# A change to a kernel

A Trainium2 kernel in raw Bass. Each change is traced through the code before it is run; then its result is given, and at the end why.

## The inputs

From the reference program:

~~~python
kernel_name = 'mk_sandwich_d1_jaxref_r4_e9ebc0'
_drawn_inputs = setup_inputs
def setup_inputs(seed: int=0):
    np.random.seed(seed)
    _w = jnp.asarray
    def _L0_attn_setup():
        import jax, jax.numpy as jnp
        import numpy as np
        B, S, HIDDEN = (2, 512, 1024)
        TP = 2
        PART = HIDDEN // TP
        NUM_HEADS = 16 // TP
        HEAD_DIM = PART // NUM_HEADS
        MASKED_BIAS = -10000.0
        key = jax.random.key(seed)
        k_x, k_wq, k_bq, k_wo, k_bo = jax.random.split(key, 5)
        x = jax.random.normal(k_x, (B, S, HIDDEN), dtype=jnp.float32)
        w_qkv = jax.random.normal(k_wq, (3 * PART, HIDDEN), dtype=jnp.float32) * 0.02
        b_qkv = jax.random.normal(k_bq, (3 * PART,), dtype=jnp.float32) * 0.02
        w_o = jax.random.normal(k_wo, (HIDDEN, PART), dtype=jnp.float32) * 0.02
        b_o = jax.random.normal(k_bo, (HIDDEN,), dtype=jnp.float32) * 0.02
        return {'x': x, 'w_qkv': w_qkv, 'b_qkv': b_qkv, 'w_o': w_o, 'b_o': b_o}
    _L0_attn_in = _L0_attn_setup()
    def _L0_ffn_setup():
        import jax, jax.numpy as jnp
        import numpy as np
        RANKS = (8, 16, 32, 64)
        TOPK = 1
        SCALING = 1.0 / 4
        key = jax.random.key(seed)
        ks = jax.random.split(key, 7)
        D_IN, D_OUT, MAX_R, N_RANKS = (1024, 1024, 64, len(RANKS))
        B_, S_ = (4, 512)
        return {'hidden_states': jax.random.normal(ks[0], (B_, S_, D_IN), jnp.float32), 'W': jax.random.normal(ks[1], (D_OUT, D_IN), jnp.float32) * 0.02, 'b': jax.random.normal(ks[2], (D_OUT,), jnp.float32) * 0.02, 'A': jax.random.normal(ks[3], (MAX_R, D_IN), jnp.float32) * 0.02, 'B': jnp.zeros((D_OUT, MAX_R), jnp.float32) + jax.random.normal(ks[4], (D_OUT, MAX_R), jnp.float32) * 0.02, 'gate_w': jax.random.normal(ks[5], (N_RANKS, D_IN), jnp.float32) * 0.02, 'gate_b': jax.random.normal(ks[6], (N_RANKS,), jnp.float32) * 0.02}
    _L0_ffn_in = _L0_ffn_setup()
    _d = {'L0_attn_x': _L0_attn_in['x'], 'L0_attn_w_qkv': _L0_attn_in['w_qkv'], 'L0_attn_b_qkv': _L0_attn_in['b_qkv'], 'L0_attn_w_o': _L0_attn_in['w_o'], 'L0_attn_b_o': _L0_attn_in['b_o'], 'L0_ffn_W': _L0_ffn_in['W'], 'L0_ffn_b': _L0_ffn_in['b'], 'L0_ffn_A': _L0_ffn_in['A'], 'L0_ffn_B': _L0_ffn_in['B'], 'L0_ffn_gate_w': _L0_ffn_in['gate_w'], 'L0_ffn_gate_b': _L0_ffn_in['gate_b']}
    _x0 = _d['L0_attn_x']
    _d['L0_attn_x'] = jax.random.normal(jax.random.fold_in(jax.random.key(seed), 1), (8, 512, 1024), dtype=_x0.dtype)
    del _x0
    return _d
def setup_inputs(seed=0):
    import zlib
    import numpy as np
    out = dict(_drawn_inputs(seed))
    spreads = {}
    factors = {'L0_ffn_b': 3.238, 'L0_ffn_gate_b': 22.242}
    for name, (base, spread) in spreads.items():
        noise = np.random.default_rng([zlib.crc32(name.encode()), seed]).standard_normal(out[name].shape)
        drawn = base * np.exp(spread * noise) if base else spread * noise
        out[name] = jnp.asarray(drawn.astype(out[name].dtype))
    for name, factor in factors.items():
        out[name] = (out[name] * factor).astype(out[name].dtype)
    return out
~~~

## The kernel

This version passes the check below. Parts that the changes do not touch are left out, as marked.

~~~python
from collections import namedtuple
from contextlib import ExitStack
import concourse.bass as bass
from concourse import mybir
ALU = mybir.AluOpType
ACT = mybir.ActivationFunctionType
AX = mybir.AxisListType
F32 = mybir.dt.float32
F32R = mybir.dt.float32r
U32 = mybir.dt.uint32
P = 128
EPS = 1e-5
MASKED = -10000.0
Programs = namedtuple("Programs", "sync gpsimd vector scalar tensor last_transposes last_weights last_values last_low", defaults=(None,) * 4)
class Constants:
    def __init__(self, nc, ctx, NG, S):
# ... lines 17 to 22 stand in the diff
        self.vt = sb("vt", [P, S], F32)
class Output:
    AHEAD = 4
    def __init__(self, nc, ctx, whole, S, D, PART, R, NAG):
        def sb(name, shape, dt, c=ctx):
            return c.enter_context(nc.sbuf_tensor(name, shape, dt))
        def sem(name):
            return whole.enter_context(nc.semaphore(name))
        KD, KV = D // P, PART // P
        self.R, self.KV = R, KV
        self.woh = sb("woh", [P, KV, D], F32R)
        with ExitStack() as early:
            wo_raw = sb("wo_raw", [P, KV, D], F32, early)
        self.wol = sb("wol", [P, KV, D], F32R)
        self.vraw = sb("vraw", [P, 2, KV, P], F32)
        self.vh = sb("vh", [P, 2, KV, P], F32R)
        self.vl = sb("vl", [P, 2, KV, P], F32R)
        self.wagh = sb("wagh", [P, KD, NAG], F32R)
        self.bo_s = sb("bo_s", [P, D], F32)
        with ExitStack() as early:
            wag_raw = sb("wag_raw", [P, KD, NAG], F32, early)
            B_raw = sb("B_raw", [P, D], F32, early)
        self.wagl = sb("wagl", [P, KD, NAG], F32R)
        self.Bl = sb("Bl", [P, D], F32R)
# ... lines 47 to 55 stand in the diff
        self.x2Th = [sb("x2Th0", [P, KD, P], F32R)]
        self.x2Tl = [sb("x2Tl0", [P, KD, P], F32R)]
        self.x2n = sb("x2n", [P, D], F32)
        self.floats = 2 * KV * D + 6 * PART + 2 * KD * (2 * PART + S) + 6 * D
        self.stats = [small[:, 12 * c:12 * c + 12] for c in range(3)]
        row = [[36 + 5 * i + j for j in range(5)] for i in range(6)]
        self.mv = [small[:, r[0]:r[0] + 2] for r in row]
        self.var_eps = [small[:, r[2]:r[2] + 1] for r in row]
        self.rstd = [small[:, r[3]:r[3] + 1] for r in row]
        self.shift = [small[:, r[4]:r[4] + 1] for r in row]
        self.gb_s = small[:, 66:70]
# ... lines 67 to 84 left out
        self.x2n_ready = sem("x2n_ready")
        self.x2_full = sem("x2_full")
        self.x2_hi = sem("x2_hi")
        self.x2_lo = sem("x2_lo")
# ... lines 89 to 96 left out
def attention_phase(nc, whole, x, wqkvT, bqk, bv, valsT, wl_late, vals_stored, ps_o, C, W, woT, bo, wagT, BT, gb):
    NB, S, D = x.shape
    E = wqkvT.shape[1]
    PART = E // 3
# ... lines 101 to 103 left out
    KD = D // P
# ... lines 105 to 107 left out
    PT_N = 1280
    PT_GROUP = [(0, 512), (512, 512), (1024, 256)]
    PT_BLOCKS = [(i, j, PT_OFF[j] + (i - j) * P) for j in range(NT) for i in range(j, NT)]
    S_OFF = {3: 0, 2: 512, 0: 896, 1: 1024}
# ... lines 112 to 141 left out
    with ExitStack() as ctx:
        def sb(name, shape, dt, c=ctx):
            return c.enter_context(nc.sbuf_tensor(name, shape, dt))
        def sem(name):
            return whole.enter_context(nc.semaphore(name))
        wh_v = sb("wh_v", [P, KD, PART], F32R)
        wl_v = sb("wl_v", [P, KEPT, PART], F32R)
        with ExitStack() as shared:
            x3 = sb("x3", [P, 2, PART], F32, shared)
        wl_v_late = sb("wl_v_late", [P, KD - KEPT, PART], F32R)
        xs = sb("xs", [P, 3, D], F32)
        wh = sb("wh", [P, KD, 2 * PART], F32R)
        wl = sb("wl", [P, KD, 2 * PART], F32R)
        xTh = sb("xTh", [P, KD, S], F32R)
        xTl = sb("xTl", [P, KD, S], F32R)
        kst, qst = [], []
        for i in range(2):
            kst.append(sb(f"kst{i}", [P, 2, 2, S], F32R))
            qst.append(sb(f"qst{i}", [P, 2, S], F32R))
        RAW = 5
        with ExitStack() as early:
            raw = sb("raw", [P, RAW, 2 * PART], F32, early)
        v = sb("v", [P, NT, NH, 2 * HD], F32R)
        PT = sb("PT", [P, ROOM * P], F32R)
        ones = sb("ones", [P, 2], F32R)
        pr = sb("pr", [P, 2, PT_N], F32)
        maskf = sb("maskf", [P, P], F32)
        masked = sb("masked", [P, 1], F32)
        cnt = sb("cnt", [P, 4], F32)
        bqk_s = sb("bqk_s", [P, 2 * NPAIR], F32)
# ... lines 172 to 183 left out
        cw = sb("cw", [P, 2, 4], F32)
# ... lines 185 to 195 stand in the diff
        w_hi = sem("w_hi")
# ... lines 197 to 202 left out
        xn_ready = sem("xn_ready")
# ... lines 204 to 246 left out
        def blocks(first, *steps):
            whole_room = PT[:, :]
            return bass.AP(tensor=whole_room.tensor, offset=first * P,
# ... lines 250 to 256 left out
        W_SPREAD = blocks(0, (W_STEP, 3))
        W_DIAGONAL = PT[:, DIAGONAL_AT * P:(DIAGONAL_AT + 3) * P]
        xf = x.rearrange("b s d -> (b s) d")
        vf = valsT.rearrange("b c t -> (b c) t")
        ident, mhalf, eps, vt = C.ident, C.mhalf, C.eps, C.vt
        W_CHUNKS = [[k] for k in range(KD)] + [[k, k + 1] for k in range(0, KD, 2)]
        def wh_chunk(n):
            ks = W_CHUNKS[n]
            return wh[:, ks[0], :] if len(ks) == 1 else wh_v[:, ks[0]:ks[0] + 2, :]
# ... lines 266 to 274 left out
        def x_half(t, b, g):
            cols = slice(g * PART, (g + 1) * PART)
            if t < 3:
                return xs[:, t, cols]
            return x3[:, g, :]
        def x_tile(t, b):
            if t < 3:
                return xs[:, t, :].rearrange("p (g c) -> p g c", g=2)
            return x3[:, :, :]
        def x_turned(t, b, g):
            return x_half(t, b, g).rearrange("p (k t) -> p k t", k=4)
        def x_place(xT, t, g):
            return xT[:, 4 * g:4 * g + 4, t * P:(t + 1) * P]
        def x0_bank(t, g):
            if t == 1:
                return ps_v if g else ps_s[:, 1024:1536]
            return ps_t[g] if t == 2 else ps_s[:, 512 * g:512 * g + 512]
        X_BANK = {(0, 0): 1, (0, 1): 1, (1, 0): 0, (1, 1): 0, (2, 1): 1, (3, 0): 1, (3, 1): 1}
        def x_bank(t, g):
            return ps_s[:, 0:512] if (t, g) == (2, 0) else ps_j[X_BANK[t, g]]
        def k_bank(p, b):
            return ps_t[0] if p == 1 and isinstance(b, int) and b == 0 else ps_j[0]
        def q_bank(p, b):
            return ps_t[1] if p == 1 and isinstance(b, int) and b == 0 else ps_j[1]
# ... lines 299 to 303 left out
        def sync(sp):
            def load_x(t, b):
                sp.dma_start(x_tile(t, b), xf[bass.ds(b * S + t * P, P), :].rearrange("p (g c) -> p g c", g=2))\
                    .then_inc(x_landed[t], 16)
            def dup_k(p, b):
# ... lines 309 to 314 stand in the diff
            def load_next(n):
# ... lines 316 to 322 left out
            def load_vals(n):
                sp.dma_start(W.vraw[:, n % 2, :, :], vals_tile(valsT, 0, n)).then_inc(W.v_landed[n % 2], 16)
            def body(b):
# ... lines 326 to 328 left out
                for h in range(SLOTS):
# ... lines 330 to 335 stand in the diff
                        dup_k((h - 7) // 2, b + 1)
                    if h >= 2:
# ... lines 338 to 341 left out
            def last_body(b):
# ... lines 343 to 353 left out
                sp.dma_start(W.bo_s[:, :], bo.partition_broadcast(P)).then_inc(W.bo_landed, 16)
# ... lines 355 to 366 left out
                sp.dma_start(W.xs[0][:, :], xf[0:P, :]).then_inc(W.x_landed[0], 16)
# ... lines 368 to 374 left out
                sp.dma_start(W.xs[0][:, :], xf[P:2 * P, :]).then_inc(W.x_landed[0], 16)
# ... lines 376 to 406 left out
        def gpsimd(pool):
            def layernorm(t, b):
                n, q = 4 * b + t, t
                pool.wait_ge(mv_ready, n + 1)
                pool.tensor_tensor(var_eps[:, q:q + 1], mv[:, q, 1:2], eps[:, :], ALU.add).then_inc(ve_done, 1)
# ... lines 412 to 418 left out
                at = x_tile(t, b)
                pool.tensor_scalar(at, at, nmean[:, q:q + 1], rstd[:, q:q + 1], ALU.add, ALU.mult)\
                    .then_inc(xn_ready, 1)
# ... lines 422 to 438 left out
            def normalise(h, b):
                H, q = 8 * b + h, h % 2
                for i in range(NT):
                    at = pr[:, q, S_OFF[i]:S_OFF[i] + (i + 1) * P]
# ... lines 443 to 482 left out
            def tile_residual(n):
                pool.wait_ge(W.x_landed[0], 16 * (n + 1))
                for half in range(2):
                    pool.wait_ge(W.z_done, 2 + 2 * n + half + 1)
                    cols = slice(PART * half, PART * half + PART)
                    pool.tensor_tensor(W.x1[n][:, cols], W.xs[0][:, cols], W.z[:, cols], ALU.add).then_inc(W.x1_done, 1)
            def last_body(b):
                turns = ((W.z_done, 2), (W.zf_done, 2), (W.out_done, 2), (W.x2_full, 2), (W.x1_done, 2),
                         (W.out_stored[0], 16), (W.out_stored[1], 16), (W.f_done, 3))
                for at, (done, turn) in enumerate(turns):
                    pool.memset(hold[:, 5 + at:6 + at], 0.0).then_inc(done, turn)
# ... lines 494 to 514 left out
            pool.memset(ident[:, :], 0.0).then_inc(consts, 1)
            pool.memset(maskf[:, :], 0.0).then_inc(consts, 1)
            pool.memset(mhalf[:, :], -0.5).then_inc(consts, 1)
            pool.memset(mone[:, :], -1.0).then_inc(consts, 1)
            pool.memset(eps[:, :], EPS).then_inc(consts, 1)
            pool.memset(C.keep[:, :], 1.0).then_inc(consts, 1)
            pool.memset(masked[:, :], MASKED).then_inc(consts, 1)
            for i in range(NT):
                pool.memset(cnt[:, i:i + 1], float(S - (i + 1) * P)).then_inc(consts, 1)
            pool.memset(wm[:, :, :], 0.0).then_inc(consts, 1)
            pool.memset(ones[:, :].bitcast(F32), 1.0).then_inc(consts, 1)
# ... lines 526 to 529 left out
            pool.memset(hold[:, 13:14], 0.0).then_inc(xn_ready, 1)
            pool.wait_ge(consts, 13)
            pool.affine_select(out=ident[:, :], in_=ident[:, :], compare_op=ALU.not_equal, fill=1.0, base=0,
                               pattern=[[-1, P]], channel_multiplier=1).then_inc(consts, 1)
            pool.affine_select(out=maskf[:, :], in_=maskf[:, :], compare_op=ALU.is_ge, fill=1.0, base=0,
                               pattern=[[-1, P]], channel_multiplier=1).then_inc(consts, 1)
# ... lines 536 to 542 left out
        def vector(dve):
            def layernorm_stats(t, b):
                q = t
                dve.wait_ge(x_landed[t], 16 * (b + 1))
                if not (isinstance(b, int) and b == 0):
                    dve.wait_ge(xn_ready, 4 * b + t - 3)
# ... lines 549 to 557 left out
            def x_back(t, g, b):
                dve.wait_ge(x_full, 8 * b - 7 + 2 * t + g)
                dve.tensor_copy(x_half(t, b, g), x_bank(t, g)[:, :]).then_inc(x_raw, 1)
# ... lines 561 to 592 left out
            def scores_max(h, b):
# ... lines 594 to 601 left out
                dve.copy_predicated(ps_s[:, 896:1024], m, masked[:, :].to_broadcast([P, P])).then_inc(mask_done, 1)
# ... lines 603 to 612 left out
            def vals_sum(h, b):
# ... lines 614 to 616 left out
                dve.scalar_tensor_tensor(out=vt[0:HD, :], in0=ps_v[0:HD, :], scalar=bv_s[:, h:h + 1],
                                         in1=vt[HD:P, :], op0=ALU.add, op1=ALU.add).then_inc(vals_ready, 1)
# ... lines 619 to 626 left out
            def tile_out(n, half, statistics=True):
# ... lines 628 to 631 left out
                dve.tensor_tensor(W.y[n][:, cols], ps_j[half][:, :], W.bo_s[:, cols], ALU.add).then_inc(W.y_done, 1)
# ... lines 633 to 650 left out
            def tile_low():
                for g in range(2):
                    dve.wait_ge(W.x2_hi, g + 1)
                    dve.tensor_tensor(W.x2Tl[0][:, 4 * g:4 * g + 4, :],
                                      ps_s[:, 512 * g:512 * g + 512].rearrange("p (k t) -> p k t", k=4),
                                      W.x2Th[0][:, 4 * g:4 * g + 4, :].bitcast(F32), ALU.subtract).then_inc(W.x2_lo, 1)
# ... lines 657 to 789 left out
            dve.wait_ge(consts, 15)
# ... lines 791 to 799 left out
        def scalar(act):
# ... lines 801 to 810 left out
            def x_back(t, g, b):
                act.wait_ge(x_full, 8 * b - 7 + 2 * t + g)
                act.activation(x_half(t, b, g), x_bank(t, g)[:, :], ACT.Copy).then_inc(x_raw, 1)
            def x_high(g, b):
# ... lines 815 to 818 left out
                for t in range(4 if g == 0 else 2):
                    act.wait_ge(x_raw, 8 * b - 7 + 2 * t + g)
                    act.activation(x_place(xTh, t, g), x_turned(t, b, g), ACT.Copy).then_inc(x_hi_act, 1)
# ... lines 822 to 857 left out
            def vals_lo_part(h, b):
# ... lines 859 to 861 left out
                act.activation(vt[HD:P, :], ps_v[HD:P, :], ACT.Copy).then_inc(vlo_done, 1)
            def next_high(n):
                what, _, raw_place, hi, _ = W.chunks[n]
                act.wait_ge(next_landed[n], 32 if what == "B" else 16)
                act.activation(hi, raw_place, ACT.Copy).then_inc(next_hi, 1)
            def tile_vals_high(n):
# ... lines 868 to 870 left out
                act.activation(W.vh[:, n % 2, :, :], W.vraw[:, n % 2, :, :], ACT.Copy).then_inc(W.v_hi, 1)
            def tile_norm(out_, in_, c, row, done, n=0):
# ... lines 873 to 875 left out
                for half in range(2):
                    cols = slice(PART * half, PART * half + PART)
                    act.activation(out_[:, cols], in_[:, cols], ACT.Identity, scale=W.rstd[row], bias=W.shift[row])\
                        .then_inc(done, 1)
            def tile_high():
                for g in range(2):
                    act.wait_ge(W.x2_full, 2 + g + 1)
# ... lines 883 to 931 left out
            def last_body(b):
# ... lines 933 to 998 left out
                tile_norm(W.x2n, W.x1[0], 1, 4, W.x2n_ready)
# ... lines 1000 to 1009 left out
                tile_vals_high(4)
# ... lines 1011 to 1016 stand in the diff
            split_w(0)
# ... lines 1018 to 1022 left out
            act.wait_ge(consts, 15)
# ... lines 1024 to 1048 left out
        def masked_weights(pe, h, b):
# ... lines 1050 to 1052 left out
            pe.matmul(ps_t[1][:, 0:3 * P], ones[:, 0:1].to_broadcast([P, P]), W_DIAGONAL,
                      start=True, stop=True).then_inc(t_full[1], 1)
        def transpose_p(pe, h, g, b):
# ... lines 1056 to 1062 left out
            else:
                pe.wait_ge(t_lo, 3 * H + 1)
            o, n = PT_GROUP[g]
            for i, j, at in PT_BLOCKS:
                if o <= at < o + n:
                    last = pe.transpose(ps_t[g % 2][:, at - o:at - o + P],
                                        pr[:, h % 2, S_OFF[i] + j * P:S_OFF[i] + (j + 1) * P], ident[:, :])
            last.then_inc(t_full[g % 2], 1)
        def last_transposes(pe):
            transpose_p(pe, NH - 1, 2, NB - 1)
        def last_weights(pe):
            masked_weights(pe, NH - 1, NB - 1)
        def last_values(pe):
            values(pe, NH - 1, NB - 1)
        def tensor(pe):
            def transpose_x0(t):
                if t > 0:
                    pe.wait_ge(xn_ready, t + 1)
                for g in range(2):
                    if t == 0:
                        pe.wait_ge(x0_first, g + 1)
                    if t == 3:
                        pe.wait_ge(x_lo_dve, g + 1)
                    for k in range(4):
                        last = pe.transpose(x0_bank(t, g)[:, k * P:(k + 1) * P], x_half(t, 0, g)[:, k * P:(k + 1) * P],
# ... lines 1088 to 1094 stand in the diff
                    pe.wait_ge(k_low, 4 * b - 1)
                elif (t, g) == (2, 1):
                    pe.wait_ge(q_low, 4 * b - 1)
                else:
                    pe.wait_ge(x_raw, 8 * b - 8 + 2 * t + g)
# ... lines 1100 to 1107 stand in the diff
                    if p == 3 and not last:
                        pe.wait_ge(x_raw, 8 * b + 4)
# ... lines 1110 to 1121 left out
            def project(kind, p, b, ks, last=False):
                ps = (k_bank if kind == "k" else q_bank)(p, b)
                first = isinstance(b, int) and b == 0 and p < 2
# ... lines 1125 to 1127 left out
                if (kind, p) == ("k", 0) and not first:
# ... lines 1129 to 1132 left out
                    for w, xT in ((wh, xTh), (wl, xTh), (wh, xTl)):
# ... lines 1134 to 1136 left out
                        for k in ks:
                            done = pe.matmul(ps[:, :], w[:, k, c:c + P], xT[:, k, :],
                                             start=(k == 0 and w is wh and xT is xTh),
                                             stop=(k == KD - 1 and xT is xTl), skip_group_check=True)
                else:
                    for k in ks:
                        for w, xT in ((wh, xTh), (wh, xTl), (wl, xTh)):
                            done = pe.matmul(ps[:, :], w[:, k, c:c + P], xT[:, k, :],
                                             start=(k == 0 and w is wh and xT is xTh), stop=(k == KD - 1 and w is wl),
                                             skip_group_check=True)
                if KD - 1 in ks:
                    done.then_inc(k_full if kind == "k" else q_full, 1)
                elif KD // 2 - 1 in ks and (kind, p) == ("q", 3):
                    done.then_inc(x_read, 1)
            def chunk(k, w, xT, first=0, last=S):
                for kind, ps in (("k", ps_j[0]), ("q", ps_j[1])):
                    c = (kind == "k") * PART
                    done = pe.matmul(ps[:, first:last], w[:, k, c:c + P], xT[:, k, first:last],
                                     start=(k == first == 0 and w is wh and xT is xTh),
                                     stop=(k == KD - 1 and w is wl), skip_group_check=True)
                    if k == KD - 1 and w is wl:
                        done.then_inc(k_full if kind == "k" else q_full, 1)
            def project_v(t, b, ks):
# ... lines 1160 to 1168 left out
                for k in ks:
                    w_high = wh_v[:, k, :]
                    for xT, w in ((xTh, w_high), (xTh, wl_values(k)), (xTl, w_high)):
                        done = pe.matmul(ps_j[t % 2][:, :], xT[:, k, t * P:(t + 1) * P], w,
                                         start=(k == 0 and xT is xTh and w is w_high), stop=(k == KD - 1 and xT is xTl))
                if KD - 1 in ks:
                    done.then_inc(v_full, 1)
# ... lines 1176 to 1191 left out
            def tile_product(n, half, ks):
# ... lines 1193 to 1199 left out
                for k in ks:
                    if (n, half, k) == (0, 0, W.KV - 1):
                        pe.wait_ge(next_lo, W.KV)
                    for a, w in ((W.vh, W.woh), (W.vh, W.wol), (W.vl, W.woh)):
                        done = pe.matmul(ps_j[half][:, :], a[:, n % 2, k, :], w[:, k, PART * half:PART * half + PART],
                                         start=(k == 0 and a is W.vh and w is W.woh), stop=(k == W.KV - 1 and a is W.vl))
                if ks[-1] == W.KV - 1:
                    done.then_inc(W.o_full, 1)
            def transpose_tile():
                pe.wait_ge(exp_done, 8 * NB)
                for g in range(2):
                    pe.wait_ge(W.x2n_ready, g + 1)
                    for k in range(4):
                        done = pe.transpose(ps_s[:, 512 * g + k * P:512 * g + (k + 1) * P],
                                            W.x2n[:, (4 * g + k) * P:(4 * g + k + 1) * P], ident[:, :])
                    done.then_inc(W.x2_full, 1)
            def step(kind, p, row, ks, last):
                if kind == "v":
                    project_v(p, row, ks)
# ... lines 1219 to 1252 left out
            def last_body(b):
                whole, first, second = range(W.KV), range(W.KV // 2), range(W.KV // 2, W.KV)
# ... lines 1255 to 1281 left out
                transpose_p(pe, NH - 1, 0, b)
# ... lines 1283 to 1288 stand in the diff
            pe.wait_ge(w_hi, 1)
            chunk(0, wh, xTh, 0, 2 * P)
            pe.wait_ge(x_lo_dve, 4)
            chunk(0, wh, xTl, 0, 2 * P)
            transpose_x0(NT - 1)
            for _ in range(8):
                pe.transpose(ps_v[:, 0:P], ident[:, :], ident[:, :])
            pe.wait_ge(x0_hi, 2 * NT)
            chunk(0, wh, xTh, 2 * P, S)
            pe.wait_ge(w0_lo, 1)
            chunk(0, wl, xTh)
            pe.wait_ge(x_lo_dve, 2 * NT)
            chunk(0, wh, xTl, 2 * P, S)
# ... lines 1302 to 1315 left out
def output_phase(nc, whole, x, valsT, vals_stored, ps_o, C, W, bf, out):
    NB, S, D = x.shape
    PART = valsT.shape[1]
# ... lines 1319 to 1323 left out
    assert 3 * GW == NAG and GW <= 512 and 2 * GW < D
    U0 = D - 2 * GW
    G0 = U0 + R
    BANK_COLS = [(0, GW), (GW, 2 * GW), (2 * GW, D)]
    BANK_ORDER = (2, 0, 1)
    KD = D // P
    KV = PART // P
    H = 512
    LAST_PIECES = [(0, H), (H, H + H // 2), (H + H // 2, D)]
    with ExitStack() as ctx:
        def sb(name, shape, dt, c=ctx):
            return c.enter_context(nc.sbuf_tensor(name, shape, dt))
        def sem(name):
            return whole.enter_context(nc.semaphore(name))
        sb("weights_room", [P, W.floats], F32)
        wagh, wagl, woh, wol, Bh, Bl = W.wagh, W.wagl, W.woh, W.wol, W.Bh, W.Bl
        vraw, vh, vl, bo_s, z, x2n = W.vraw, W.vh, W.vl, W.bo_s, W.z, W.x2n
        stats, mv, var_eps, rstd, shift = W.stats, W.mv, W.var_eps, W.rstd, W.shift
        ident, mhalf, eps, keep = C.ident, C.mhalf, C.eps, C.keep
        y = [sb("y4", [P, D], F32), *W.y[1:], sb("y3", [P, D], F32)]
        xs = W.xs + [sb("xt1", [P, D], F32)]
        x1 = W.x1 + [sb(f"x1_{i}", [P, D], F32) for i in range(2, 4)]
        x2Th = W.x2Th + [sb("x2Th1", [P, KD, P], F32R)]
        x2Tl = W.x2Tl + [sb("x2Tl1", [P, KD, P], F32R)]
        bf_s = sb("bf_s", [P, D], F32)
# ... lines 1349 to 1351 left out
        tmax = sb("tmax", [P, 2], F32)
# ... lines 1353 to 1359 stand in the diff
        ps_x = ctx.enter_context(nc.psum_tensor("ps_x", [P, 2, 512], F32))
        ps_u = ctx.enter_context(nc.psum_tensor("ps_u", [P, 512], F32))
# ... lines 1362 to 1364 left out
        mv_ready, ln_ready, z_done, x1_done = W.mv_ready, W.ln_ready, W.z_done, W.x1_done
# ... lines 1366 to 1372 stand in the diff
        ut_full = sem("ut_full")
        ut_ready = sem("ut_ready")
# ... lines 1375 to 1382 left out
        def sync(sp):
            def load_v(b, i):
                sp.dma_start(vraw[:, i % 2, :, :], vals_tile(valsT, b, i)).then_inc(v_landed[i % 2], 16)
            def load_x(b, i):
                sp.dma_start(xs[(i + 1) % 2][:, :], xf[bass.ds(b * S + i * P, P), :])\
                    .then_inc(x_landed[(i + 1) % 2], 16)
            def body(b, left):
                for i in range(4):
                    if i + AHEAD + 1 < left:
                        sp.wait_ge(v_ready, 4 * b + i + AHEAD)
                        load_v(b, i + AHEAD + 1)
                    if i + 3 < left:
                        sp.wait_ge(x1_done, 2 * (4 * b + i) + 6)
                        load_x(b, i + 3)
                    if i + 2 < left:
                        sp.wait_ge(x2n_ready, 2 * (4 * b + i + 2) + 2)
                        sp.dma_start(x2r[:, :].bitcast(F32), x2n[:, :]).then_inc(x2_moved, 16)
                    if i + 1 < left:
                        sp.wait_ge(out_done, 2 + 2 * (4 * b + i + 1))
                        sp.dma_start(outf[bass.ds(b * S + i * P, P), :], x1[i % 4][:, :]).then_inc(out_stored[i % 2], 16)
                        continue
                    for piece, (lo, hi) in enumerate(LAST_PIECES):
                        sp.wait_ge(out_done, 2 + 2 * (4 * b + i) + piece + 1)
                        sp.dma_start(outf[bass.ds(b * S + i * P, P), lo:hi], x1[i % 4][:, lo:hi])\
# ... lines 1407 to 1416 left out
        def gpsimd(pool):
# ... lines 1418 to 1426 left out
            def first_residual(b, i):
# ... lines 1428 to 1430 left out
                for half in range(2):
                    pool.wait_ge(z_done, 2 + 2 * (4 * b + i) + half + 1)
                    cols = slice(H * half, H * half + H)
                    pool.tensor_tensor(x1[i % 4][:, cols], xs[(i + 1) % 2][:, cols], z[:, cols], ALU.add).then_inc(x1_done, 1)
# ... lines 1435 to 1441 left out
            def body(b, last):
                for i in range(4):
# ... lines 1444 to 1449 left out
                    if last and i == 3:
                        pool.wait_ge(mv_ready[2], 4 * b + i + 1)
                        pool.tensor_tensor(rstd[row(2, i)], var_eps[row(2, i)], mhalf[:, :], ALU.pow).then_inc(ln_ready[2], 1)
# ... lines 1453 to 1460 left out
        def vector(dve, last_low):
# ... lines 1462 to 1466 left out
            def attention_out(b, i):
                n, at = 4 * b + i, y[i % 4]
# ... lines 1469 to 1502 left out
            def x2_low(b, i):
                for g in range(2):
                    dve.wait_ge(x2_hi, 2 * (4 * b + i) + g + 1)
                    dve.tensor_tensor(x2Tl[i % 2][:, 4 * g:4 * g + 4, :],
                                      ps_x[:, g, :].rearrange("p (k t) -> p k t", k=4),
                                      x2Th[i % 2][:, 4 * g:4 * g + 4, :].bitcast(F32), ALU.subtract).then_inc(x2_lo, 1)
# ... lines 1509 to 1575 left out
        def scalar(act):
# ... lines 1577 to 1585 left out
            def second_norm(b, i):
                n = 4 * b + i
                act.wait_ge(x2_full, 2 + 2 * n)
                act.wait_ge(ln_ready[1], n + 1)
                for half in range(2):
                    cols = slice(H * half, H * half + H)
                    scaled(x2n[:, cols], x1[i % 4][:, cols], row(1, i)).then_inc(x2n_ready, 1)
            def x2_high(b, i):
                for g in range(2):
                    act.wait_ge(x2_full, 2 + 2 * (4 * b + i) + g + 1)
                    act.activation(x2Th[i % 2][:, 4 * g:4 * g + 4, :], ps_x[:, g, :].rearrange("p (k t) -> p k t", k=4),
                                   ACT.Copy).then_inc(x2_hi, 1)
            def v_high(b, i):
                act.wait_ge(v_landed[i % 2], 16 * (2 * b + i // 2 + 1))
                act.wait_ge(o_full, 2 * (4 * b + i) - 2)
                act.activation(vh[:, i % 2, :, :], vraw[:, i % 2, :, :], ACT.Copy).then_inc(v_hi, 1)
            def u_transposed(n):
                act.wait_ge(ut_full, n + 1)
                act.activation(uT[:, :], ps_u[:, 0:P], ACT.Copy).then_inc(ut_ready, 1)
# ... lines 1605 to 1614 left out
            def body(b, last, first=False):
                for i in range(4):
# ... lines 1617 to 1619 left out
                    if not last and not (first and i == 0):
# ... lines 1621 to 1627 left out
                        second_norm(b, i + 2)
                    if not (last and i == 3):
# ... lines 1630 to 1636 stand in the diff
                body(b, False)
            body(NB - 1, True)
        def tensor(pe, last_transposes, last_weights, last_values):
            def attention_product(b, i):
                n = 4 * b + i
                pe.wait_ge(v_ready, n + 1)
                for half in range(2):
                    pe.wait_ge(y_done, 2 * n - 1 + half)
                    cols = slice(H * half, H * half + H)
                    for k in range(KV):
                        for a, w in ((vh, woh), (vh, wol), (vl, woh)):
                            last = pe.matmul(ps_o[:, half, :], a[:, i % 2, k, :], w[:, k, cols],
                                             start=(k == 0 and a is vh and w is woh), stop=(k == KV - 1 and a is vl))
                    last.then_inc(o_full, 1)
            def transpose_x2(n):
                if isinstance(n, int) and n == 1:
                    for g in range(2):
                        pe.wait_ge(x2n_ready, 2 * n + g + 1)
                        pe.wait_ge(x2_lo, 2 * n - 1 + g)
                        for k in range(4):
                            last = pe.transpose(ps_x[:, g, k * P:(k + 1) * P],
                                                x2n[:, (4 * g + k) * P:(4 * g + k + 1) * P], ident[:, :])
                        last.then_inc(x2_full, 1)
                    return
                pe.wait_ge(x2_moved, 16 * (n - 1))
                for g in range(2):
                    pe.wait_ge(x2_lo, 2 * n - 1 + g)
                    for k in range(4):
                        last = pe.transpose(ps_x[:, g, k * P:(k + 1) * P].bitcast(F32R),
                                            x2r[:, (4 * g + k) * P:(4 * g + k + 1) * P], ident_r[:, :])
                    last.then_inc(x2_full, 1)
            LOW_READY = {4: 1, 5: 2}
            def low_rank(banks):
                for g in banks:
                    lo, hi = BANK_COLS[g]
                    for Bp in (Bh, Bl):
                        last = pe.matmul(ps_f[:, g, 0:hi - lo], uT[:, :], Bp[:, lo:hi], start=False,
                                         stop=(Bp is Bl), skip_group_check=True)
                    last.then_inc(f_full, 1)
            def ffn(b, i, last_tiles, first=False):
                n = 4 * b + i
                xh, xl = x2Th[i % 2], x2Tl[i % 2]
                pe.wait_ge(x2_lo, 2 * n + 2)
                pe.wait_ge(next_lo_pool, 4)
                for m, g in enumerate(BANK_ORDER):
                    cols = slice(GW * g, GW * g + GW)
                    pe.wait_ge(f_done, 3 * n + m + 1)
                    for k in range(KD):
# ... lines 1685 to 1692 left out
                        if first and g == 2 and k == 0:
                            last_transposes(pe)
                        if first and g == 2 and k == 2:
                            last_weights(pe)
                        if first and g == 2 and k == KD // 2:
# ... lines 1698 to 1705 stand in the diff
                                transpose_x2(n + 1)
                        if g == 1 and k == KD // 2 - 1 and last_tiles:
# ... lines 1708 to 1719 left out
            def body(b, last, first=False):
                for i in range(4):
                    ffn(b, i, last, first and i == 0)
# ... lines 1723 to 1729 left out
def build(nc, valsT, wl_late, out, x, wqkvT, bqk, bv, woT, bo, wagT, bf, gb, BT):
    with ExitStack() as whole:
        C = Constants(nc, whole, gb.shape[0], x.shape[1])
        with ExitStack() as room:
            W = Output(nc, room, whole, *x.shape[1:], woT.shape[0], BT.shape[0], wagT.shape[1])
        vals_stored = whole.enter_context(nc.semaphore("vals_stored"))
# ... lines 1736 to 1760 left out
def kernel(L0_attn_x, L0_attn_w_qkv, L0_attn_b_qkv, L0_attn_w_o, L0_attn_b_o, L0_ffn_W, L0_ffn_b, L0_ffn_A,
           L0_ffn_B, L0_ffn_gate_w, L0_ffn_gate_b):
    import numpy as np
    import concourse.bacc as bacc
# ... lines 1765 to 1769 left out
    arrays = {
# ... lines 1771 to 1777 left out
        "bf": c(L0_ffn_b),
# ... lines 1779 to 1785 stand in the diff
    wl_late = nc.dram_tensor("wl_late", (P, 2, part), F32, kind="Internal").ap()
# ... lines 1787 to 1790 left out
~~~

## The check

Each version is built for the chip and then run in the instruction-level simulator with its race detector on. The run must end, and the outputs must be finite and agree with the reference within bounds. A version can fail by a data race, a semaphore race, a deadlock, NaN or inf, wrong values, a read of memory that it has not written, or a refusal by the build. The simulator fills memory that was never written with NaN and refuses most reads of bytes that still belong to an earlier tile.

## Change 1, to the kernel above

~~~diff
--- before.py
+++ after.py
@@ -17,6 +17,7 @@
         def sb(name, shape, dt):
             return ctx.enter_context(nc.sbuf_tensor(name, shape, dt))
         self.ident = sb("ident", [P, P], F32)
+        self.ident_words = sb("ident_words", [P, P], F32R)
         self.mhalf = sb("mhalf", [P, 1], F32)
         self.eps = sb("eps", [P, 1], F32)
         self.keep = sb("keep", [P, NG], F32)
@@ -47,9 +48,8 @@
         self.Bh = sb("Bh", [P, D], F32R)
         self.y = [sb(f"y{i}", [P, D], F32) for i in range(3)]
         used = 2 * KD * NAG + 2 * D + D + 3 * D
-        small = sb("small", [P, 2 * KD * (2 * PART + S) - used - 2 * P], F32)
+        small = sb("small", [P, 2 * KD * (2 * PART + S) - used - P], F32)
         self.uT = sb("uT", [P, P], F32R)
-        self.ident_r = sb("ident_r", [P, P], F32R)
         self.z = sb("z", [P, D], F32)
         self.xs = [sb("xt0", [P, D], F32)]
         self.x1 = [sb("x1_0", [P, D], F32), self.y[0]]
@@ -185,11 +185,14 @@
         den = sb("den", [P, 2, 4], F32)
         rden = sb("rden", [P, 2, 4], F32)
         wn = sb("wn", [P, 2, 4], F32)
+        x_words = sb("x_words", [P, 3, D], F32R)
         ps_s = ctx.enter_context(nc.psum_tensor("ps_s", [P, 3 * 512], F32))
         ps_j = [ps_o[:, i, :] for i in range(2)]
         ps_t = [ctx.enter_context(nc.psum_tensor(f"ps_t{i}", [P, 512], F32)) for i in range(2)]
         ps_v = ctx.enter_context(nc.psum_tensor("ps_v", [P, 512], F32))
         x_landed = [sem(f"x_landed{i}") for i in range(NT)]
+        words_landed = [sem(f"words_landed{i}") for i in range(3)]
+        ident_turned = sem("ident_turned")
         w_landed = [sem(f"w_landed{i}") for i in range(RAW)]
         bias_landed = sem("bias_landed")
         consts = sem("consts")
@@ -309,6 +312,9 @@
                 sp.wait_ge(k_low, 4 * b + p + 1)
                 sp.dma_start(kst[p % 2][HD:P, 0, :, :].bitcast(F32), kst[p % 2][0:HD, 0, :, :].bitcast(F32)).then_inc(k_dup[p % 2], 16)
                 sp.dma_start(kst[p % 2][0:HD, 1, :, :].bitcast(F32), kst[p % 2][HD:P, 1, :, :].bitcast(F32)).then_inc(k_dup[p % 2], 16)
+            def move_words(t, b):
+                sp.wait_ge(xn_ready, 4 * b + t + 1)
+                sp.dma_start(x_words[:, t, :].bitcast(F32), xs[:, t, :]).then_inc(words_landed[t], 16)
             def store_vals(h, b):
                 sp.wait_ge(vals_ready, 1 + 8 * b + h + 1)
                 sp.dma_start(vf[bass.ds(b * PART + h * HD, HD), :], vt[0:HD, :]).then_inc(vals_stored, 16)
@@ -330,6 +336,8 @@
                     if h == 2:
                         sp.wait_ge(v_full, 4 * b + 4)
                         load_x(3, b + 1)
+                    if h < 3:
+                        move_words(h, b + 1)
                     if h in (3, 5):
                         dup_k((h + 1) // 2, b)
                     if h in (7, 9):
@@ -1011,6 +1019,8 @@
             def split_w(n):
                 act.wait_ge(w_landed[n % RAW], 16 * (n // RAW + 1))
                 act.activation(wh_chunk(n), raw_chunk(n), ACT.Copy).then_inc(w_hi, 1)
+            act.wait_ge(consts, 15)
+            act.activation(C.ident_words[:, :], ident[:, :], ACT.Copy).then_inc(ident_turned, 1)
             normalise_x0()
             x0_high(0)
             x0_high(1)
@@ -1088,7 +1098,10 @@
                                             ident[:, :])
                     last.then_inc(x0_full, 1)
             def transpose_x(t, g, b):
-                pe.wait_ge(xn_ready, 4 * b + t + 1)
+                if t < 3:
+                    pe.wait_ge(words_landed[t], 16 * b)
+                else:
+                    pe.wait_ge(xn_ready, 4 * b + t + 1)
                 if (t, g) == (0, 0):
                     pe.wait_ge(v_low, 4 * b)
                 elif (t, g) == (1, 0):
@@ -1100,8 +1113,13 @@
                     if (t, g) == (2, 0):
                         pe.wait_ge(exp_done, 8 * b - 4)
                 for k in range(4):
-                    last = pe.transpose(x_bank(t, g)[:, k * P:(k + 1) * P], x_half(t, b, g)[:, k * P:(k + 1) * P],
-                                        ident[:, :])
+                    if t < 3:
+                        first = g * PART + k * P
+                        last = pe.transpose(x_bank(t, g)[:, k * P:(k + 1) * P].bitcast(F32R),
+                                            x_words[:, t, first:first + P], C.ident_words[:, :])
+                    else:
+                        last = pe.transpose(x_bank(t, g)[:, k * P:(k + 1) * P], x_half(t, b, g)[:, k * P:(k + 1) * P],
+                                            ident[:, :])
                 last.then_inc(x_full, 1)
             def bank_free(kind, p, b, last):
                 if kind == "k":
@@ -1283,6 +1301,7 @@
                 transpose_p(pe, NH - 1, 1, b)
                 tile_product(3, 1, whole[3:])
             pe.wait_ge(consts, 15)
+            pe.wait_ge(ident_turned, 1)
             for t in range(NT - 1):
                 transpose_x0(t)
             pe.wait_ge(x0_hi, 4)
@@ -1353,7 +1372,7 @@
         bank_stats = sb("bank_stats", [P, 18], F32)
         um = sb("um", [P, R], F32)
         us = sb("us", [P, 2 * R], F32)
-        uT, ident_r = W.uT, W.ident_r
+        uT, ident_r = W.uT, C.ident_words
         x2r = sb("x2r", [P, D], F32R)
         f = sb("f", [P, D], F32)
         ps_f = ctx.enter_context(nc.psum_tensor("ps_f", [P, 3, 512], F32))
@@ -1366,7 +1385,6 @@
         x2n_ready, x2_full, x2_hi, x2_lo = W.x2n_ready, W.x2_full, W.x2_hi, W.x2_lo
         f_done, zf_done, out_done = W.f_done, W.zf_done, W.out_done
         next_lo, next_lo_pool = W.next_lo, W.next_lo_pool
-        ident_ready = sem("ident_ready")
         x2_moved = sem("x2_moved")
         u_full = sem("u_full")
         us_ready = sem("us_ready")
@@ -1630,7 +1648,6 @@
                         last_norm(n)
                     else:
                         last_centre()
-            act.activation(ident_r[:, :], C.ident[:, :], ACT.Copy).then_inc(ident_ready, 1)
             second_norm(0, 1)
             body(0, False, True)
             with act.Fori(1, NB - 1) as b:
@@ -1698,8 +1715,6 @@
                             last_values(pe)
                         if g == 1 and k == (0 if last_tiles else KD - 3):
                             pe.wait_ge(us_ready, n + 1)
-                            if first:
-                                pe.wait_ge(ident_ready, 1)
                             pe.transpose(ps_u[:, 0:P].bitcast(F32R), us[:, :].bitcast(F32R), ident_r[:, :])\
                                 .then_inc(ut_full, 1)
                             if not last_tiles:
@@ -1779,7 +1794,7 @@
         "gb": c(L0_ffn_gate_b),
         "BT": c(np.asarray(L0_ffn_B).T),
     }
-    nc = bacc.Bacc("TRN2", target_bir_lowering=False, num_devices=1)
+    nc = bacc.Bacc("TRN2", target_bir_lowering=False, num_devices=1, dynamic_dma_scratch_size=1024)
     aps = {k: nc.dram_tensor(f"in_{k}", a.shape, mybir.dt.from_np(a.dtype), kind="ExternalInput").ap()
            for k, a in arrays.items()}
     valsT = nc.dram_tensor("valsT", (x.shape[0], part, x.shape[1]), F32, kind="Internal").ap()
~~~

### Trace

1. Hunks in order.
- `Constants` gains `ident_words` [P,P] F32R, 512 bytes per partition.
- `small` grows by P floats and `ident_r` is removed from `Output`.
- `x_words` [P,3,D] F32R appears at the end of the attention buffers, with `words_landed[0..2]` and `ident_turned`.
- Sync gains `move_words`, called at h = 0, 1, 2 for batch b+1.
- ACT writes `ident_words` at its start.
- `transpose_x` reads `x_words` for t < 3 and waits on `words_landed[t]`.
- PE waits on `ident_turned`.
- The output phase takes `ident_r` from `C.ident_words` and loses `ident_ready`, its increment and its wait.
- The DMA scratch becomes 1024 bytes.

2. Space. `x_words` takes 3·1024·4 = 12288 bytes and `ident_words` 512, so the attention phase grows by 12800. The Trainium skill (SBUF page) gives 224 KiB active with a 16 KiB descriptor scratch taken out. Cutting 16384 to 1024 frees 15360. Since 12800 < 15360, the attention phase fits if it fitted before. The output phase grows by 512 only. The new scratch matters only to DMAs from the Pool queue; printed Pool code issues none, while the hidden Pool lines cannot be read.

3. Does the `Output` layout move? Before: small = X−2P, then uT P, `ident_r` P, together X. After: small = X−P, then uT P, again X. `z`, `xs` and `x1` keep their offsets from the room's start, and `self.floats` stays true. The slices of `small` start at its front, so they do not move. uT now lies where `ident_r` was, and its printed writer is `u_transposed`, after `ut_full`, deep in the output phase. Everything behind `Constants` shifts by the same amount, attention buffers and room alike, so the overlays agree.

4. Who writes `ident_words`? ACT waits `consts >= 15`. Pool increments: seven memsets, four for `cnt`, `wm`, `ones`, which is 13, then two `affine_select`, which is 15. Pool's printed waits there are only `consts` 13, so no cycle with ACT is visible. The copy increments `ident_turned` on completion, and PE waits for 1 before any transpose. PE's own program order carries that wait to `transpose_x2` and the `us` transpose. The removed `ident_ready` had protected only the copy it followed, as far as its buffer goes.

5. Could that removed wait also have guarded `ps_u`? Its transpose still follows `us_ready >= n + 1`. `us` comes from u, whose production has its own `u_full` semaphore, so PE work on u precedes this point. The exact matmul lines are left out. The later ACT read waits `ut_full`. No printed line makes `ident_ready` the guard of the bank.

6. Counts of `xn_ready`. One Pool memset gives 1, standing for tile 0 of batch 0; tiles 1 to 3 give 2, 3, 4. Tile t of batch b then gives 4b+t+1. In sync `body(0)`, `move_words(0, 1)` waits 5, `move_words(1, 1)` 6 and `move_words(2, 1)` 7. These match batch 1. In a middle trip b = 3, batch 4 tile 2 waits 19, which is right. `body(NB-2)` serves batch NB−1 with NB = 8: tile 0 waits 29. `last_body` has no next batch to prepare.

7. Counts of `words_landed[t]`. The first move is for batch 1 and brings 16. `transpose_x(t, g, 1)` waits 16·1; batch 7 waits 112 after seven moves. Each tile has its own semaphore. Can two moves of one tile be in flight together, filling the count early? The move for batch b+1 needs the Pool normalisation of b+1, which needs the new x. That load replaces the batch b contents that came back through `x_back` after `x_full`, itself after both PE halves. The load's release lines (326 to 328) are left out; the same release was already needed to avoid destroying turned x.

8. WAR on `xs`. The move reads `xs[:, t, :]`, and `x_back` later writes `x_half(t, b, g)`. `x_back` waits `x_full` at 8b−7+2t+g. PE increments `x_full` only after waiting for the full 16 of the move, which carries both halves. The DMA page of the skill says only the full increment means all data landed, and 16·b is exactly that. So the DMA read is finished before the writeback: closed by `pe.wait_ge(words_landed[t], 16 * b)`.

9. WAR on `x_words`. PE's reads for batch b end before `x_full`; copies back, then reload, then normalisation precede the next `move_words`. The chain of step 7 orders it. For t < 3 the dropped direct `xn_ready` wait is replaced transitively, since the move waited it. For t = 3 the old wait stays.

10. Operand legality. Input and identity are F32R, and the output is `.bitcast(F32R)`. The DMA views its destination as F32, equal to its source, so no cast is asked of the SP queue. The same arrangement stands in the `x2r` transpose (DMA through a F32 view, F32R identity, F32R PSUM view). There the result is split into high and low parts too, so a bit-preserving path is already relied upon. Columns: g = 1, k = 3 gives first = 512+384 = 896, end 1024, inside D. Tile 2, g = 0 goes to `ps_s[:, 0:512]`, one bank, as before. The bank waits in the function are unchanged.

11. Could sync block forever? At h = 0 it waits for tile 0 of batch b+1, at h = 2 for tile 2, before the `store_vals` that begins for h >= 2. `load_x(3, b + 1)` precedes the h = 2 move. If DVE computed tile 2's statistics behind a `vals_sum` needing that store, a cycle would form. The DVE and Pool slot orders are left out. Printed hints favour early layernorms: `bank_free` for p = 3 needs `x_raw` 8b+4, so tiles 0 and 1 of the next batch are already turned before pair 3's projection, and `dup_k(3)` is at h = 5. Tile 2's transpose needs `exp_done` 8b+4, and nothing printed fixes its normalisation after slot 2. This stays open, with no printed line making the cycle.

12. Weighing. The layout sums, counts, operand types and buffer reuse all agree. The riskiest new access is the DMA read of `xs` against `x_back`, closed by PE's wait on `words_landed`. The remaining risk is the unseen slot order around the new sync waits, a possible hang, and then hidden Pool DMAs. The forecast is a pass.

Verdict before the run: it passes the check (chance of passing: 77 in 100).

### Result

The version passed the check. It also gave the right result on a Trainium2 chip.

## Why change 1 passed

A near version read memory that it had not written, or went out of bounds:

~~~text
RuntimeError: Attempt to read data for sbuf tensor ident_words (id: 7) accessed memory that's potentially conflicting with
  - ident (line 20, 
~~~

From that version to this one (the hunks that bear on the fault; 13 others are left out):

~~~diff
--- before.py
+++ after.py
@@ -17,6 +17,5 @@
         def sb(name, shape, dt):
             return ctx.enter_context(nc.sbuf_tensor(name, shape, dt))
-        with ExitStack() as early:
-            self.ident = early.enter_context(nc.sbuf_tensor("ident", [P, P], F32))
+        self.ident = sb("ident", [P, P], F32)
         self.ident_words = sb("ident_words", [P, P], F32R)
         self.mhalf = sb("mhalf", [P, 1], F32)
@@ -151,11 +148,7 @@
         wl_v = sb("wl_v", [P, KEPT, PART], F32R)
         with ExitStack() as shared:
-            with ExitStack() as early:
-                x3 = sb("x3", [P, 2, PART], F32, early)
-            x3_words = sb("x3_words", [P, 2, PART], F32R, shared)
+            x3 = sb("x3", [P, 2, PART], F32, shared)
         wl_v_late = sb("wl_v_late", [P, KD - KEPT, PART], F32R)
-        with ExitStack() as early:
-            xs = sb("xs", [P, 3, D], F32, early)
-        xs_words = sb("xs_words", [P, 3, D], F32R)
+        xs = sb("xs", [P, 3, D], F32)
         wh = sb("wh", [P, KD, 2 * PART], F32R)
         wl = sb("wl", [P, KD, 2 * PART], F32R)
@@ -195,4 +186,5 @@
         rden = sb("rden", [P, 2, 4], F32)
         wn = sb("wn", [P, 2, 4], F32)
+        x_words = sb("x_words", [P, 3, D], F32R)
         ps_s = ctx.enter_context(nc.psum_tensor("ps_s", [P, 3 * 512], F32))
         ps_j = [ps_o[:, i, :] for i in range(2)]
@@ -200,4 +192,6 @@
         ps_v = ctx.enter_context(nc.psum_tensor("ps_v", [P, 512], F32))
         x_landed = [sem(f"x_landed{i}") for i in range(NT)]
+        words_landed = [sem(f"words_landed{i}") for i in range(3)]
+        ident_turned = sem("ident_turned")
         w_landed = [sem(f"w_landed{i}") for i in range(RAW)]
         bias_landed = sem("bias_landed")
@@ -322,4 +313,7 @@
                 sp.dma_start(kst[p % 2][HD:P, 0, :, :].bitcast(F32), kst[p % 2][0:HD, 0, :, :].bitcast(F32)).then_inc(k_dup[p % 2], 16)
                 sp.dma_start(kst[p % 2][0:HD, 1, :, :].bitcast(F32), kst[p % 2][HD:P, 1, :, :].bitcast(F32)).then_inc(k_dup[p % 2], 16)
+            def move_words(t, b):
+                sp.wait_ge(xn_ready, 4 * b + t + 1)
+                sp.dma_start(x_words[:, t, :].bitcast(F32), xs[:, t, :]).then_inc(words_landed[t], 16)
             def store_vals(h, b):
                 sp.wait_ge(vals_ready, 1 + 8 * b + h + 1)
@@ -343,4 +337,6 @@
                         sp.wait_ge(v_full, 4 * b + 4)
                         load_x(3, b + 1)
+                    if h < 3:
+                        move_words(h, b + 1)
                     if h in (3, 5):
                         dup_k((h + 1) // 2, b)
@@ -1024,4 +1020,6 @@
                 act.wait_ge(w_landed[n % RAW], 16 * (n // RAW + 1))
                 act.activation(wh_chunk(n), raw_chunk(n), ACT.Copy).then_inc(w_hi, 1)
+            act.wait_ge(consts, 15)
+            act.activation(C.ident_words[:, :], ident[:, :], ACT.Copy).then_inc(ident_turned, 1)
             normalise_x0()
             x0_high(0)
@@ -1097,9 +1095,12 @@
                         pe.wait_ge(x_lo_dve, g + 1)
                     for k in range(4):
-                        last = pe.transpose(x0_bank(t, g)[:, k * P:(k + 1) * P].bitcast(F32R), x_words(t, g, k),
-                                            ident_words[:, :])
+                        last = pe.transpose(x0_bank(t, g)[:, k * P:(k + 1) * P], x_half(t, 0, g)[:, k * P:(k + 1) * P],
+                                            ident[:, :])
                     last.then_inc(x0_full, 1)
             def transpose_x(t, g, b):
-                pe.wait_ge(xn_ready, 4 * b + t + 1)
+                if t < 3:
+                    pe.wait_ge(words_landed[t], 16 * b)
+                else:
+                    pe.wait_ge(xn_ready, 4 * b + t + 1)
                 if (t, g) == (0, 0):
                     pe.wait_ge(v_low, 4 * b)
@@ -1113,6 +1114,11 @@
                         pe.wait_ge(exp_done, 8 * b - 4)
                 for k in range(4):
-                    last = pe.transpose(x_bank(t, g)[:, k * P:(k + 1) * P].bitcast(F32R), x_words(t, g, k),
-                                        ident_words[:, :])
+                    if t < 3:
+                        first = g * PART + k * P
+                        last = pe.transpose(x_bank(t, g)[:, k * P:(k + 1) * P].bitcast(F32R),
+                                            x_words[:, t, first:first + P], C.ident_words[:, :])
+                    else:
+                        last = pe.transpose(x_bank(t, g)[:, k * P:(k + 1) * P], x_half(t, b, g)[:, k * P:(k + 1) * P],
+                                            ident[:, :])
                 last.then_inc(x_full, 1)
             def bank_free(kind, p, b, last):
@@ -1296,4 +1302,5 @@
                 tile_product(3, 1, whole[3:])
             pe.wait_ge(consts, 15)
+            pe.wait_ge(ident_turned, 1)
             for t in range(NT - 1):
                 transpose_x0(t)
@@ -1305,5 +1312,5 @@
             transpose_x0(NT - 1)
             for _ in range(8):
-                pe.transpose(ps_v[:, 0:P].bitcast(F32R), ident_words[:, :], ident_words[:, :])
+                pe.transpose(ps_v[:, 0:P], ident[:, :], ident[:, :])
             pe.wait_ge(x0_hi, 2 * NT)
             chunk(0, wh, xTh, 2 * P, S)
~~~

The new F32R transposes could most easily have broken at the identity. In this version `self.ident = sb("ident", [P, P], F32)` and `self.ident_words` are separate live tensors. The second is filled by `act.activation(C.ident_words[:, :], ident[:, :], ACT.Copy).then_inc(ident_turned, 1)` after `consts` 15, and PE passes `pe.wait_ge(ident_turned, 1)` before its first transpose.

The near version closed `ident` in an `early` ExitStack, so `ident_words` took the same bytes. Nothing in its differing lines writes under the name `ident_words`, yet PE read it. The message names that pair: the read of `ident_words` conflicts with `ident`. The rule that the simulator refuses most reads, under one tensor's name, of bytes written under another's comes from the message and the stated check, not from a skill page.

The same pattern stood in the printed allocations of `xs_words` and `x3_words`; the message names only the identity, so it gives no result for those. Here, from batch 1 on, tiles 0 to 2 go through a real DMA into `x_words`, and `pe.wait_ge(words_landed[t], 16 * b)` needs the full count, which the DMA page makes the sign that all data landed.

The trace in hindsight. The forecast was right. Step 4 decided it: a writer under the new name, 7 + 4 + 1 + 1 + 2 = 15 on `consts`, and PE's wait. Steps 6 to 9 close the `x_words` reuse.

Step 7 is false in "itself after both PE halves": `x_full` rises once per half, so in batch 1 `x_back(0, 0, 1)` waits 1 and `x_back(0, 1, 1)` waits 2; each returns its own half only. The reuse order still holds.

Step 2's hidden Pool DMAs, step 5's matmul lines, step 7's load release and step 11's slot order and `store_vals` place rested on left-out lines. The pass settles the fit, and in the simulator the possible hang; the chip run gave the right result too.

To carry over. When a change feeds an engine a second tensor name of another dtype, check that some instruction writes those bytes under that name, and that the reader waits for it; overlaying a closed allocation supplies no such write.
